# A change to a kernel

A Trainium2 kernel in Tile for eight cores. Each change is traced through the code before it is run; then its result is given, and at the end why.

## The inputs

From the reference program:

~~~python
kernel_name = 'mk_adaln_d1_jaxref_r8_4522d5'
~~~

The reference program's inputs, by name, type and shape, before any split over the cores:

~~~text
L0_attn_x: bfloat16 [4, 512, 128]
L0_attn_Wq: bfloat16 [128, 128]
L0_attn_bq: bfloat16 [128]
L0_attn_Wk: bfloat16 [128, 128]
L0_attn_bk: bfloat16 [128]
L0_attn_Wv: bfloat16 [128, 128]
L0_attn_bv: bfloat16 [128]
L0_attn_Wo: bfloat16 [128, 128]
L0_attn_bo: bfloat16 [128]
L0_attn_gamma: bfloat16 [128]
L0_attn_beta: bfloat16 [128]
L0_ffn_gate_w: bfloat16 [128, 8]
L0_ffn_gate_b: bfloat16 [8]
L0_ffn_w1: bfloat16 [8, 128, 512]
L0_ffn_b1: bfloat16 [8, 512]
L0_ffn_w2: bfloat16 [8, 512, 128]
L0_ffn_b2: bfloat16 [8, 128]
L0_ffn_ln_g: bfloat16 [128]
L0_ffn_ln_b: bfloat16 [128]
L0_c: bfloat16 [4, 128]
L0_wmod: bfloat16 [128, 768]
~~~

## The kernel

This version passes the check below.

~~~python
import numpy as np
import ml_dtypes
from concourse import mybir
import concourse.bass as bass
import concourse.tile as tile
F = mybir.ActivationFunctionType
A = mybir.AluOpType
ET = mybir.EngineType
BF = mybir.dt.bfloat16
F32 = mybir.dt.float32
GROUPS = [list(range(8))]
EPS = 1e-5
TEMP = 0.9
SCALE = 1.0 / float(np.sqrt(8.0))
NEG = -1.0e37
def input_shard_spec():
    return {
        "L0_attn_x": (("core_a", "core_b"), None, None),
        "L0_c": (("core_a", "core_b"), None),
    }
def _consts():
    p = np.arange(128)
    ident = np.eye(128)
    ones_v = np.zeros((128, 4, 32))
    for v in range(4):
        ones_v[:, v, 8 * v : 8 * v + 8] = 1.0
    qmask = np.zeros((128, 4))
    for v in range(4):
        qmask[:, v] = (p // 8) % 4 == v
    ind = np.zeros((128, 4, 128))
    for c in range(4):
        ind[c, c] = ind[32 + c, c] = 1.0
    return np.concatenate([ident, qmask, ones_v.reshape(128, 128), ind.reshape(128, 512)], axis=1)
def _masks():
    p = np.arange(128)
    kc, kp = p // 64, p % 64
    q = np.arange(64)
    return np.stack([np.where(2 * kp[:, None] + kc[:, None] <= 2 * q[None, :] + par, 0.0, NEG) for par in range(2)])
def kernel(tc, ins, outs):
    nc = tc.nc
    x, out = ins["L0_attn_x"], outs[0]
    w1, w2 = ins["L0_ffn_w1"], ins["L0_ffn_w2"]
    P = 128
    cst_np = _consts().astype(ml_dtypes.bfloat16)
    NCST = cst_np.shape[1]
    cst_d = nc.inline_tensor(cst_np, name="cst")
    msk_d = nc.inline_tensor(_masks().astype(ml_dtypes.bfloat16), name="msk")
    idf_d = nc.inline_tensor(np.eye(128, dtype=np.float32), name="idf")
    with (
        tc.sbuf_pool(name="c", bufs=1) as cp,
        tc.sbuf_pool(name="wk", bufs=2) as wk,
        tc.sbuf_pool(name="big", bufs=3) as bp,
        tc.psum_pool(name="ps", bufs=1) as pp,
        tc.manual_schedule(engines={ET.PE, ET.Activation, ET.DVE, ET.Pool, ET.SP}),
    ):
        spare = []
        def ps_S():
            if spare:
                spare.append(spare.pop(0))
                return spare[-1]
            return pp.tile([P, 1024], F32, name="S", tag="S", bufs=2)
        def ps_m(shape, dt=F32, name="m"):
            return pp.tile(shape, dt, name=name, tag="m", bufs=2)
        held = []
        def ps_acc(i):
            return held[i] if held else pp.tile([P, 512], F32, name="po", tag=("O", "Sm")[i], bufs=1)
        def sb(shape, dt, name):
            return cp.tile(shape, dt, name=name)
        fin = [sb([P, 128], BF, f"fin{t}") for t in range(2)]
        every = [sb([P, 8, 128], BF, f"every{t}") for t in range(2)]
        xa = sb([P, 2, 256], BF, "xa")
        cst = sb([P, NCST], BF, "cst")
        ccol = sb([P, 1], BF, "ccol")
        bq = sb([P, 1], F32, "bq")
        mask = sb([P, 64], BF, "mask")
        wq, wkk, wv, wo = (sb([P, 128], BF, n) for n in ("wq", "wkk", "wv", "wo"))
        wmod = sb([P, 768], BF, "wmod")
        bv = sb([P, 128], BF, "bv")
        rows = sb([P, 4, 128], BF, "rows")
        bo = sb([1, 128], BF, "bo")
        gwf = sb([P, 8], F32, "gwf")
        gbr = sb([P, 8], F32, "gbr")
        b1t = sb([36, 4, 128], BF, "b1t")
        b2 = sb([8, 128], BF, "b2")
        w1s = sb([P, 8, 512], BF, "w1s")
        w2s = sb([P, 8, 4, 128], BF, "w2s")
        idf = sb([P, 128], F32, "idf")
        xo = sb([P, 2, 128], BF, "xo")
        def rowb(name):
            return ins[name][:].partition_broadcast(P)
        def colv(ap):
            return ap.rearrange("(p o) -> p o", o=1)
        nc.scalar.preload_act_table_set("natural_log_exp_and_others")
        nc.sync.dma_start(out=xa[:], in_=x[0].rearrange("(h p c) d -> p h (c d)", h=2, c=2))
        nc.scalar.dma_start(out=ccol[:], in_=colv(ins["L0_c"][0, :]))
        nc.scalar.dma_start(out=wmod[:], in_=ins["L0_wmod"][:, :])
        nc.scalar.dma_start(out=cst[:, 0:260], in_=cst_d[:, 0:260])
        pid_sp = nc.sync.partition_id()
        par_sp = pid_sp % 2
        nc.sync.dma_start(out=mask[:].unsqueeze(1), in_=msk_d.rearrange("r k q -> k r q")[:, bass.ds(par_sp, 1), :])
        nc.gpsimd.dma_start(out=wkk[:], in_=ins["L0_attn_Wk"][:, :])
        nc.gpsimd.dma_start(out=wq[:], in_=ins["L0_attn_Wq"][:, :])
        nc.gpsimd.dma_start(out=bq[:], in_=colv(ins["L0_attn_bq"][:]))
        nc.gpsimd.dma_start(out=wv[:], in_=ins["L0_attn_Wv"][:, :])
        nc.gpsimd.dma_start(out=bv[:], in_=rowb("L0_attn_bv"))
        nc.sync.dma_start(out=rows[:, 0, :], in_=rowb("L0_attn_gamma"))
        nc.sync.dma_start(out=rows[:, 1, :], in_=rowb("L0_attn_beta"))
        xv = x[0].rearrange("(t p r) d -> p t r d", t=2, r=2)
        nc.sync.dma_start(out=xo[:].unsqueeze(2), in_=xv[:, :, bass.ds(par_sp, 1), :])
        nc.sync.dma_start(out=wo[:], in_=ins["L0_attn_Wo"][:, :])
        nc.sync.dma_start(out=bo[:], in_=ins["L0_attn_bo"][:].rearrange("(o d) -> o d", o=1))
        nc.sync.dma_start(out=w1s[:], in_=w1[:, :, :].rearrange("e d f -> d e f"))
        nc.sync.dma_start(out=cst[0:36, 260:], in_=cst_d[0:36, 260:])
        b1v = ins["L0_ffn_b1"][:, :].rearrange("(g h) (c p) -> h c g p", h=2, c=4)
        for hh in range(2):
            nc.sync.dma_start(out=b1t[32 * hh : 32 * hh + 4], in_=b1v[hh])
        nc.sync.dma_start(out=idf[:], in_=idf_d[:, :])
        nc.sync.dma_start(out=b2[:], in_=ins["L0_ffn_b2"][:, :])
        nc.gpsimd.dma_start(out=gwf[:], in_=ins["L0_ffn_gate_w"][:, :])
        nc.gpsimd.dma_start(out=gbr[:], in_=rowb("L0_ffn_gate_b"))
        nc.sync.dma_start(out=rows[:, 2, :], in_=rowb("L0_ffn_ln_g"))
        nc.sync.dma_start(out=rows[:, 3, :], in_=rowb("L0_ffn_ln_b"))
        nc.sync.dma_start(out=w2s[:], in_=w2[:, :, :].rearrange("e (c p) d -> p e c d", c=4))
        ident = cst[:, 0:128]
        qmask = cst[:, 128:132]
        onesv = cst[:, 132:260].rearrange("p (v m) -> p v m", v=4)
        ind = cst[:, 260:772]
        dz = sb([P, 512], BF, "dz")
        nc.vector.memset(dz[:], 0.0)
        epst = sb([P, 1], F32, "epst")
        nc.vector.memset(epst[:], EPS)
        vz = sb([P, 4, 544], BF, "vz")
        nc.vector.memset(vz[:], 0.0)
        onec = sb([P, 1], BF, "onec")
        nc.vector.memset(onec[:], 1.0)
        sel = sb([P, 16, 128], F32, "sel")
        ones = sb([1, 128], BF, "ones")
        nc.vector.memset(ones[:], 1.0)
        zt = [sb([P, 128], BF, f"zt{t}") for t in range(2)]
        mhalf = sb([P, 2], F32, "mhalf")
        nc.vector.memset(mhalf[:], -0.5)
        warm = pp.tile([P, 512], F32, name="warm", tag="O", bufs=1)
        def dummy(n):
            for _ in range(n):
                nc.tensor.matmul(warm[:], dz[:, 0:128], dz[:], start=True, stop=True)
        pid_pe = nc.tensor.partition_id()
        par_pe = pid_pe % 2
        dummy(6)
        def ln_stats(src, n, tag):
            st = wk.tile([P, n, 6], F32, name="st" + tag)
            for i in range(n):
                nc.vector.bn_stats(st[:, i, :], src(i))
            return st
        def ln_aggr(st, n, tag):
            mv = wk.tile([P, n, 2], F32, name="mv" + tag)
            for i in range(n):
                nc.vector.bn_aggr(mv[:, i, :], st[:, i, :])
            return mv
        def ln_rows(src, n, tag):
            return ln_aggr(ln_stats(src, n, tag), n, tag)
        def rstd_act(mv, n, tag):
            ln = wk.tile([P, n], F32, name="ln" + tag)
            rs = wk.tile([P, n], F32, name="rs" + tag)
            nc.scalar.activation(ln[:], mv[:, :, 1], F.Ln, bias=epst[:])
            nc.scalar.activation(rs[:], ln[:], F.Exp, scale=-0.5)
            return rs
        def rstd_pool(mv, n, tag):
            rs = wk.tile([P, n], F32, name="rs" + tag)
            ve = wk.tile([P, n], F32, name="ve" + tag)
            nc.vector.tensor_scalar(ve[:], mv[:, :, 1], EPS, None, op0=A.add)
            nc.gpsimd.tensor_tensor(rs[:], ve[:], mhalf[:, 0:n], op=A.pow)
            return rs
        hT = sb([P, 2, 2, 2, 64], BF, "hT")
        kT = sb([P, 2, 2, 128], BF, "kT")
        qT = sb([P, 4, 2, 128], BF, "qT")
        cf = sb([P, 4], F32, "cf")
        silu = sb([P, 1], BF, "silu")
        modc = sb([P, 4], F32, "modc")
        pm = ps_m([P, 4], name="pm")
        sa, ca1, sbc, cb1 = (modc[:, i : i + 1] for i in range(4))
        def xrow(h):
            return lambda i: xa[:, h, 128 * i : 128 * i + 128]
        def z_op(z, h, mv, rs):
            for i in range(2):
                nc.vector.tensor_scalar(z[:, i, :], xrow(h)(i), mv[:, i, 0:1], rs[:, i : i + 1], op0=A.subtract, op1=A.mult)
        nc.scalar.activation(cf[:, 0:1], ccol[:], F.Exp, scale=-1.0)
        mv0 = ln_rows(xrow(0), 2, "a0")
        nc.vector.tensor_scalar(cf[:, 1:2], cf[:, 0:1], 1.0, None, op0=A.add)
        rs0 = rstd_act(mv0, 2, "a0")
        nc.vector.reciprocal(cf[:, 2:3], cf[:, 1:2])
        nc.vector.tensor_tensor(silu[:], ccol[:], cf[:, 2:3], op=A.mult)
        for i, ch in enumerate((0, 1, 3, 4)):
            nc.tensor.matmul(pm[:, i : i + 1], wmod[:, 128 * ch : 128 * ch + 128], silu[:], start=True, stop=True)
        z0 = wk.tile([P, 2, 128], BF, name="z")
        z_op(z0, 0, mv0, rs0)
        nc.vector.tensor_copy(modc[:, 0::2], pm[:, 0::2])
        nc.vector.tensor_scalar(modc[:, 1::2], pm[:, 1::2], 1.0, None, op0=A.add)
        def h_half(h, z):
            pt = ps_m([P, 2, 128], BF, name="pt")
            for i in range(2):
                nc.tensor.transpose(pt[:, i, :], z[:, i, :], ident)
            nc.vector.tensor_scalar(
                hT[:, h].rearrange("d j c i -> d c j i"), pt[:].rearrange("d c (j i) -> d c j i", j=2), ca1, sa, op0=A.mult, op1=A.add
            )
        def fill(ap, k, start=True):
            for i in range(k):
                nc.tensor.matmul(ap, dz[:, 0:128], dz[:, 0 : ap.shape[-1]], start=start and i == 0, stop=True, skip_group_check=True)
        pk1 = []
        def k_half(h, eng, k=0):
            pk = ps_m([P, 256], name="pk")
            fill(pk[:], k)
            nc.tensor.matmul(pk[:], wkk[:], hT[:, h].rearrange("d j c i -> d (j c i)"), start=True, stop=True)
            if eng is None:
                pk1.append(pk)
            elif eng == "act":
                nc.scalar.activation(kT[:, h].rearrange("d c p -> d (c p)"), pk[:], F.Copy)
            else:
                nc.vector.tensor_copy(kT[:, h].rearrange("d c p -> d (c p)"), pk[:])
        def q_half(h):
            pq = ps_m([P, 128], name="pq")
            hv = hT[:, h].rearrange("d j c i -> d j (c i)")
            nc.tensor.matmul(pq[:].rearrange("e (j i) -> e j i", j=2), wq[:], hv[:, :, bass.ds(par_pe * 64, 64)], start=True, stop=True)
            nc.vector.scalar_tensor_tensor(
                qT[:, :, h, :],
                pq[:].unsqueeze(1).to_broadcast([P, 4, 128]),
                bq[:],
                qmask.unsqueeze(2).to_broadcast([P, 4, 128]),
                op0=A.add,
                op1=A.mult,
            )
        def v_half(h):
            pv = ps_m([P, 2, 128], name="pv")
            for i in range(2):
                nc.tensor.matmul(pv[:, i, :], hT[:, h, i].rearrange("d c i -> d (c i)"), wv[:], start=True, stop=True)
            for i in range(2):
                dst = vz[:, 2 * h + i, :].rearrange("p (v x) -> p v x", x=136)[:, :, 0:128].rearrange("p v (g m) -> p v g m", g=4)[:, :, :, 0:8]
                nc.vector.tensor_tensor(
                    dst,
                    pv[:, i, :].rearrange("p (g v d) -> p v g d", g=4, v=4),
                    bv[:].rearrange("p (g v d) -> p v g d", g=4, v=4),
                    op=A.add,
                )
        vzm = vz[:, :, 0:512].rearrange("p j (v g m) -> p j v g m", v=4, g=4)
        st1 = wk.tile([P, 2, 6], F32, name="sta1")
        nc.vector.bn_stats(st1[:, 0, :], xrow(1)(0))
        h_half(0, z0)
        dummy(1)
        nc.vector.bn_stats(st1[:, 1, :], xrow(1)(1))
        mv1 = ln_aggr(st1, 2, "a1")
        k_half(0, "act")
        q_half(0)
        steps = [(t, j, gp) for t in range(2) for j in range(2 + 2 * t) for gp in range(2)]
        S_of, P_of, O_of = {}, {}, {}
        def width(t, j):
            return 64 if j == 2 * t + 1 else 128
        def alloc_S(n):
            t, j, gp = steps[n]
            w = width(t, j)
            diag = j >= 2 * t
            S = ps_S()
            if w == 128:
                Sv = S[:].rearrange("k (g v q) -> k g v q", g=2, v=4)
            else:
                Sv = S[:].rearrange("k (g x) -> k g x", g=2)[:, :, 0:256].rearrange("k g (v q) -> k g v q", v=4)
            if diag:
                for g2 in range(2):
                    nc.tensor.matmul(
                        Sv[:, g2, :, 0:64], ident, mask[:].unsqueeze(1).to_broadcast([P, 4, 64]), start=True, stop=False, skip_group_check=True
                    )
            S_of[n] = Sv
        def emit_S(n):
            t, j, gp = steps[n]
            w = width(t, j)
            q0 = 128 - w
            diag = j >= 2 * t
            if n not in S_of:
                alloc_S(n)
            Sv = S_of[n]
            for g2 in range(2):
                g = 2 * gp + g2
                lh = kT[32 * g : 32 * g + 32, j // 2, j % 2, :]
                nc.tensor.matmul(Sv[:, g2], lh, qT[32 * g : 32 * g + 32, :, t, q0:], start=not diag, stop=True, skip_group_check=True)
        def emit_exp(n):
            t, j, gp = steps[n]
            w = width(t, j)
            pT = bp.tile([P, 2, 4, w], BF, name="pT", tag=f"pT{w}", bufs=6)
            nc.scalar.activation(pT[:], S_of.pop(n), F.Exp, scale=SCALE)
            P_of[n] = pT
        def emit_PV(t, j, n, vs=range(4)):
            w = width(t, j)
            q0 = 128 - w
            if j == 0 and 0 in vs:
                O_of[t] = (ps_acc(0), ps_acc(1))
            po, psm = O_of[t]
            pts = [P_of[n - 1], P_of[n]]
            last = j == 2 * t + 1
            for v in vs:
                st = j == 0 and v == 0
                en = last and v == 3
                for g in range(4):
                    nc.tensor.matmul(
                        po[32 * g : 32 * g + 32, q0:128], vzm[:, j, v, g, :], pts[g // 2][:, g % 2, v, :], start=st, stop=en, skip_group_check=True
                    )
                for g in range(4):
                    nc.tensor.matmul(
                        psm[32 * g : 32 * g + 32, q0:128], onesv[:, v, :], pts[g // 2][:, g % 2, v, :], start=st, stop=en, skip_group_check=True
                    )
        G1 = sb([P, 128], F32, "G1")
        B1 = sb([P, 128], F32, "B1")
        G3 = sb([P, 128], F32, "G3")
        B3 = sb([P, 128], F32, "B3")
        xb = sb([P, 2, 128], F32, "xb")
        x1 = sb([P, 2, 128], F32, "x1")
        x1b = sb([P, 2, 128], F32, "x1b")
        pg = sb([P, 2, 8], F32, "pg")
        pgT = sb([8, 2, 128], BF, "pgT")
        acc = [sb([P, 128], F32, f"acc{t}") for t in range(2)]
        accb = [sb([P, 128], F32, f"accb{t}") for t in range(2)]
        sg = sb([P, 2, 128], F32, "sg")
        gg = sb([P, 2, 128], F32, "gg")
        gr = sb([P, 2, 128], F32, "gr")
        silub = sb([P, 128], BF, "silub")
        silo = sb([P, 128], BF, "silo")
        def mod_rows_a():
            nc.gpsimd.tensor_tensor(cf[:, 3:4], ccol[:], cf[:, 2:3], op=A.mult)
            nc.gpsimd.tensor_copy(silub[:], cf[:, 3:4].to_broadcast([P, 128]))
            nc.gpsimd.tensor_tensor(silo[:], cf[:, 3:4].to_broadcast([P, 128]), silub[:], op=A.subtract)
        def mod_rows_b():
            pr = ps_m([P, 2, 128], name="pr")
            for i, ch in enumerate((2, 5)):
                nc.tensor.matmul(pr[:, i, :], silub[:], wmod[:, 128 * ch : 128 * ch + 128], start=True, stop=False)
                nc.tensor.matmul(pr[:, i, :], silo[:], wmod[:, 128 * ch : 128 * ch + 128], start=False, stop=True)
            nc.vector.tensor_copy(gr[:], pr[:])
        def clamp_lo(i):
            g, s_, o = gr[:, i, :], sg[:, i, :], gg[:, i, :]
            nc.gpsimd.tensor_scalar(s_, g, 0.0, 0.5, op0=A.is_ge, op1=A.subtract)
            nc.gpsimd.tensor_tensor(o, g, s_, op=A.mult)
        def clamp_hi(i):
            s_, o = sg[:, i, :], gg[:, i, :]
            nc.gpsimd.tensor_scalar(o, o, 0.125, 4.0, op0=A.max, op1=A.mult)
            nc.gpsimd.tensor_tensor(o, o, s_, op=A.mult)
        def mod_rows_c():
            clamp_lo(0)
            clamp_hi(0)
            nc.gpsimd.tensor_tensor(G1[:], gg[:, 0, :], rows[:, 0, :], op=A.mult)
            nc.gpsimd.tensor_tensor(B1[:], gg[:, 0, :], rows[:, 1, :], op=A.mult)
            for t in range(2):
                nc.gpsimd.tensor_tensor(xb[:, t, :], xo[:, t, :], B1[:], op=A.add)
        def mod_rows_d():
            nc.gpsimd.tensor_tensor(G3[:], gg[:, 1, :], rows[:, 2, :], op=A.mult)
            nc.gpsimd.tensor_tensor(B3[:], gg[:, 1, :], rows[:, 3, :], op=A.mult)
        rr = [sb([P, 128], F32, f"rr{t}") for t in range(2)]
        py_of, oT_of = {}, {}
        def norm(t, first=False):
            po, psm = O_of[t]
            oT_of[t] = wk.tile([P, 128], BF, name="oT")
            if t == 0:
                po_s, sm_s = wk.tile([P, 128], F32, name="po_s"), wk.tile([P, 128], F32, name="sm_s")
                nc.vector.tensor_copy(sm_s[:], psm[:, 0:128])
                nc.vector.tensor_copy(po_s[:], po[:, 0:128])
                if first:
                    nc.vector.tensor_copy(kT[:, 1].rearrange("d c p -> d (c p)"), pk1[0][:])
                nc.vector.reciprocal(rr[t][:], sm_s[:])
                po = po_s
            else:
                lns = wk.tile([P, 128], F32, name="lns")
                nc.scalar.activation(lns[:], psm[:, 0:128], F.Ln)
                nc.scalar.activation(rr[t][:], lns[:], F.Exp, scale=-1.0)
            nc.vector.tensor_tensor(oT_of[t][:], po[:, 0:128], rr[t][:], op=A.mult)
        lgs = [sb([P, 8], F32, f"lg{t}") for t in range(2)]
        nbs = [sb([P, 1], F32, f"nb{t}") for t in range(2)]
        def post(t, first=False):
            norm(t, first)
            yield
            py = ps_m([P, 128], name="py")
            nc.tensor.matmul(py[:], ones[:], bo[:], start=True, stop=False)
            nc.tensor.matmul(py[:], oT_of[t][:], wo[:], start=False, stop=True)
            yield
            mv = ln_rows(lambda i: py[:], 1, "y")
            rs = rstd_pool(mv, 1, "y")
            ty = wk.tile([P, 128], F32, name="ty")
            nc.vector.scalar_tensor_tensor(ty[:], py[:], mv[:, 0, 0:1], G1[:], op0=A.subtract, op1=A.mult)
            yield
            nc.vector.scalar_tensor_tensor(x1[:, t, :], ty[:], rs[:], xb[:, t, :], op0=A.mult, op1=A.add)
            mv = ln_rows(lambda i: x1[:, t, :], 1, "x")
            rs = rstd_pool(mv, 1, "x")
            yield
            z2 = wk.tile([P, 128], F32, name="z2")
            nc.vector.tensor_scalar(z2[:], x1[:, t, :], mv[:, 0, 0:1], rs[:], op0=A.subtract, op1=A.mult)
            yield
            pz = ps_m([P, 128], name="pz")
            nc.tensor.transpose(pz[:], z2[:], idf[:])
            yield
            nc.vector.tensor_scalar(zt[t][:], pz[:], cb1, sbc, op0=A.mult, op1=A.add)
            h2 = wk.tile([P, 128], F32, name="h2")
            nc.vector.tensor_scalar(h2[:], pz[:], cb1, sbc, op0=A.mult, op1=A.add)
            yield
            pl = ps_m([P, 8], name="pl")
            nc.tensor.matmul(pl[:], h2[:], gwf[:], start=True, stop=True)
            yield
            lg, nb = lgs[t], nbs[t]
            nc.vector.tensor_tensor(lg[:], pl[:], gbr[:], op=A.add)
            top = wk.tile([P, 8], F32, name="top")
            nc.vector.max(top[:], lg[:])
            th = wk.tile([P, 8], F32, name="th")
            nc.vector.tensor_scalar(nb[:], top[:, 0:1], top[:, 1:2], -0.5 / TEMP, op0=A.add, op1=A.mult)
            yield
            nc.scalar.activation(th[:], lg[:], F.Tanh, bias=nb[:], scale=1.0 / TEMP)
            yield
            nc.vector.tensor_scalar(th[:], th[:], 0.5, 0.5, op0=A.mult, op1=A.add)
            nc.vector.scalar_tensor_tensor(pg[:, t, :], lg[:], top[:, 1:2], th[:], op0=A.is_ge, op1=A.mult)
            yield
            ppg = ps_m([8, 128], name="ppg")
            nc.tensor.transpose(ppg[:], pg[:, t, :], idf[:])
            nc.vector.tensor_copy(pgT[:, t, :], ppg[:])
            pb = ps_m([P, 128], name="pb")
            nc.tensor.matmul(pb[:], pgT[:, t, :], b2[:], start=True, stop=True)
            yield
            nc.vector.tensor_tensor(acc[t][:], pb[:], acc[t][:], op=A.add)
        H_of, G_of, Y_of, T_of, A_of = {}, {}, {}, {}, {}
        def bias(t, ep):
            S = ps_S()
            Sv = S[:].rearrange("f (e c q) -> f e c q", e=2, c=4)
            for e2 in range(2):
                r0 = 32 * e2
                nc.tensor.matmul(
                    Sv[:, e2].rearrange("f c q -> f (c q)"), b1t[r0 : r0 + 4, ep, :], ind[r0 : r0 + 4, :], start=True, stop=False, skip_group_check=True
                )
            H_of[t, ep] = Sv
            T_of[t, ep] = S
        def main(t, ep):
            Sv = H_of[t, ep]
            for e2 in range(2):
                e = 2 * ep + e2
                for c in range(4):
                    nc.tensor.matmul(
                        Sv[:, e2, c, :], w1s[:, e, 128 * c : 128 * c + 128], zt[t][:], start=False, stop=True, skip_group_check=True
                    )
        def ffn1(t, ep):
            bias(t, ep)
            main(t, ep)
        def gelu(t, ep):
            G = bp.tile([P, 2, 4, 128], BF, name="G", tag="G", bufs=8)
            Sv = H_of.pop((t, ep))
            if (t, ep) == (1, 3):
                for e2 in range(2):
                    nc.scalar.activation(G[:, e2], Sv[:, e2], F.Gelu)
            else:
                nc.scalar.activation(G[:], Sv, F.Gelu)
            G_of[t, ep] = G
        def ffn2(t, ep):
            G = G_of.pop((t, ep))
            pfa = ps_acc(ep % 2)
            pf = pfa[:, 0:256].rearrange("p (e d) -> p e d", e=2)
            A_of[ep % 2] = pfa
            for e2 in range(2):
                e = 2 * ep + e2
                for c in range(4):
                    nc.tensor.matmul(pf[:, e2, :], G[:, e2, c, :], w2s[:, e, c, :], start=c == 0, stop=c == 3)
            Y_of[t, ep] = pf
        def combine(t, ep):
            pf = Y_of.pop((t, ep))
            for e2 in range(2):
                e = 2 * ep + e2
                o = accb[t] if e in (1, 3, 5) else acc[t]
                if ep == 0:
                    nc.vector.tensor_scalar(o[:], pf[:, e2, :], pg[:, t, e : e + 1], None, op0=A.mult)
                else:
                    nc.vector.scalar_tensor_tensor(o[:], pf[:, e2, :], pg[:, t, e : e + 1], o[:], op0=A.mult, op1=A.add)
        def merge(t):
            nc.vector.tensor_tensor(acc[t][:], accb[t][:], acc[t][:], op=A.add)
        fin_of = {}
        def finish_a(t):
            mv = ln_rows(lambda i: acc[t][:], 1, "f")
            rs = rstd_pool(mv, 1, "f")
            tf = wk.tile([P, 128], F32, name="tf")
            nc.vector.scalar_tensor_tensor(tf[:], acc[t][:], mv[:, 0, 0:1], G3[:], op0=A.subtract, op1=A.mult)
            fin_of[t] = (tf, rs)
        def finish_b(t):
            tf, rs = fin_of.pop(t)
            nc.vector.scalar_tensor_tensor(fin[t][:], tf[:], rs[:], x1b[:, t, :], op0=A.mult, op1=A.add)
        def finish(t):
            finish_a(t)
            finish_b(t)
        ov = out[:, :, :].rearrange("b (t p r) d -> t p b (r d)", t=2, r=2)
        def gather(t):
            with tc.collective(replica_groups=GROUPS, shared_outs=[every[t][:]], sems=1, stream=t) as cc:
                cc.remote_dma_broadcast_einops(every[t][:], fin[t][:], remote_sem=cc.sems[0], repeat="R p f -> S p R f")
                cc.wait_inc(cc.sems[0], 16, acquire=[every[t][:]])
            nc.sync.dma_start(out=ov[t], in_=every[t][:].rearrange("p (b r) d -> p b (r d)", b=4))
        okt = [sb([P, 2, 128], BF, f"ok{t}") for t in range(2)]
        flag = sb([1, 1], mybir.dt.int32, "flag")
        def check_rows(t, c0=0, c1=128):
            nc.gpsimd.tensor_scalar(okt[t][:, 0, c0:c1], rr[t][:, c0:c1], 1e-30, None, op0=A.is_ge)
            nc.gpsimd.tensor_scalar(okt[t][:, 1, c0:c1], rr[t][:, c0:c1], 1e30, None, op0=A.is_le)
        def check_sum():
            pc = ps_m([1, 128], name="pc")
            for i in range(4):
                nc.tensor.matmul(pc[:], onec[:], okt[i // 2][:, i % 2, :], start=i == 0, stop=i == 3)
            yield
            nc.vector.tensor_reduce(flag[:], pc[:], axis=mybir.AxisListType.X, op=A.min)
        def exact_attention(t):
            mx = cp.tile([P, 16], F32, name="mx", tag="mx", bufs=1)
            nc.vector.memset(mx[:], NEG)
            own = [n for n in range(len(steps)) if steps[n][0] == t]
            for n in own:
                _, j, gp = steps[n]
                w = width(t, j)
                emit_S(n)
                Sv = S_of.pop(n)
                sc = cp.tile([P, 2, 4, 128], F32, name="sc", tag="sc", bufs=1)
                if w < 128:
                    nc.vector.memset(sc[:], NEG)
                nc.vector.tensor_copy(sc[:, :, :, 128 - w :], Sv)
                for g2 in range(2):
                    pq = ps_m([P, 4, 128], name="pq")
                    for v in range(4):
                        nc.tensor.transpose(pq[:, v, :], sc[:, g2, v, :], idf[:])
                    m4 = wk.tile([P, 4], F32, name="m4")
                    nc.vector.tensor_reduce(m4[:], pq[:], axis=mybir.AxisListType.X, op=A.max)
                    mh = mx[:, 8 * gp + 4 * g2 : 8 * gp + 4 * g2 + 4]
                    nc.vector.tensor_tensor(mh, mh, m4[:], op=A.max)
            nc.vector.tensor_scalar(mx[:], mx[:], -1.0, None, op0=A.mult)
            pq = ps_m([16, 128], name="pq")
            nc.tensor.transpose(pq[:], mx[:], idf[:])
            mxT = cp.tile([P, 128], F32, name="mxT", tag="mxT", bufs=1)
            nc.vector.memset(mxT[:], 0.0)
            nc.vector.tensor_copy(mxT[0:16, :], pq[:])
            for n in own:
                _, j, gp = steps[n]
                q0 = 128 - width(t, j)
                emit_S(n)
                for i in range(8):
                    h = 8 * gp + i
                    nc.tensor.matmul(
                        S_of[n][:, i // 4, i % 4, :], sel[:, h, :], mxT[:, q0:], start=False, stop=True, skip_group_check=True
                    )
                emit_exp(n)
                if gp == 1:
                    emit_PV(t, j, n)
        gens = {}
        def adv(t, k=1):
            if t not in gens:
                gens[t] = post(t)
            for _ in range(k):
                next(gens[t], None)
        def x1b_op(t):
            nc.gpsimd.tensor_tensor(x1b[:, t, :], x1[:, t, :], B3[:], op=A.add)
        ve1 = wk.tile([P, 2], F32, name="ve1")
        rs1 = wk.tile([P, 2], F32, name="rs1")
        nc.gpsimd.tensor_scalar(ve1[:], mv1[:, :, 1], EPS, None, op0=A.add)
        nc.gpsimd.tensor_tensor(rs1[:], ve1[:], mhalf[:], op=A.pow)
        mod_rows_a()
        alloc_S(0)
        v_half(0)
        emit_S(0)
        alloc_S(1)
        emit_S(1)
        z1 = wk.tile([P, 2, 128], BF, name="z")
        z_op(z1, 1, mv1, rs1)
        h_half(1, z1)
        def step(n):
            emit_exp(n)
            if n + 2 < len(steps):
                emit_S(n + 2)
        def more(k):
            pw = ps_m([P, 512], name="pw")
            fill(pw[:], k)
        dummy(1)
        emit_exp(0)
        emit_S(2)
        q_half(1)
        mod_rows_b()
        step(1)
        step(2)
        emit_PV(0, 0, 1)
        mod_rows_c()
        step(3)
        emit_PV(0, 1, 3)
        k_half(1, None)
        step(4)
        gens[0] = post(0, True)
        adv(0)
        v_half(1)
        step(5)
        emit_PV(1, 0, 5)
        step(6)
        clamp_lo(1)
        adv(0)
        adv(0)
        clamp_hi(1)
        step(7)
        emit_PV(1, 1, 7)
        adv(0)
        mod_rows_d()
        step(8)
        adv(0)
        step(9)
        emit_PV(1, 2, 9)
        emit_exp(10)
        adv(0)
        adv(0)
        check_rows(0)
        emit_exp(11)
        emit_PV(1, 3, 11)
        adv(1)
        nc.scalar.preload_act_table_set("gelu_and_others")
        bias(0, 0)
        main(0, 0)
        check_rows(1)
        adv(1)
        adv(0)
        gelu(0, 0)
        bias(0, 1)
        main(0, 1)
        adv(1)
        adv(0)
        adv(0)
        gelu(0, 1)
        cs = check_sum()
        next(cs)
        more(1)
        x1b_op(0)
        bias(0, 2)
        main(0, 2)
        adv(1)
        adv(0)
        next(cs, None)
        gelu(0, 2)
        adv(1)
        bias(0, 3)
        main(0, 3)
        adv(1)
        gelu(0, 3)
        adv(1)
        bias(1, 0)
        flag_v = nc.values_load(flag[0:1, 0:1], engines=(ET.PE, ET.Activation, ET.DVE, ET.Pool, ET.SP), min_val=0, max_val=512)
        spare.extend([T_of[0, 3], T_of[1, 0]])
        held.extend([ps_acc(0), ps_acc(1)])
        def ffn_tail(fast):
            gelu(1, 0)
            adv(1)
            bias(1, 1)
            main(1, 1)
            adv(1)
            adv(1)
            gelu(1, 1)
            if fast:
                ffn2(0, 0)
                adv(0)
                combine(0, 0)
                ffn2(0, 1)
                combine(0, 1)
            adv(1)
            bias(1, 2)
            main(1, 2)
            gelu(1, 2)
            if fast:
                adv(0)
                ffn2(0, 2)
                combine(0, 2)
                merge(0)
                ffn2(0, 3)
                combine(0, 3)
                finish_a(0)
            x1b_op(1)
            bias(1, 3)
            main(1, 3)
            gelu(1, 3)
            adv(1)
            ffn2(1, 0)
            combine(1, 0)
            if fast:
                finish_b(0)
            adv(1)
            ffn2(1, 1)
            combine(1, 1)
            ffn2(1, 2)
            combine(1, 2)
            merge(1)
            ffn2(1, 3)
        with tc.If(flag_v >= 512, preferred_fallthrough_block=True) as cmp:
            main(1, 0)
            ffn_tail(True)
        with cmp.Else():
            nc.scalar.preload_act_table_set("natural_log_exp_and_others")
            nc.vector.memset(sel[:], 0.0)
            for h in range(16):
                nc.vector.tensor_copy(sel[0:16, h, :], idf[0:16, h : h + 1].to_broadcast([16, 128]))
            for t in range(2):
                exact_attention(t)
                gens[t] = post(t)
                adv(t, 7)
                x1b_op(t)
                if t == 0:
                    nc.scalar.preload_act_table_set("gelu_and_others")
                    adv(0, 4)
                    for ep in range(4):
                        ffn1(0, ep)
                        gelu(0, ep)
                        ffn2(0, ep)
                        combine(0, ep)
                        if ep == 2:
                            merge(0)
                    adv(0, 9)
                    finish(0)
                    nc.scalar.preload_act_table_set("natural_log_exp_and_others")
            nc.scalar.preload_act_table_set("gelu_and_others")
            ffn1(1, 0)
            ffn_tail(False)
        gather(0)
        combine(1, 3)
        finish(1)
        gather(1)
~~~

## The check

Each version is built for the chip and then run in the instruction-level simulator with its race detector on. The run must end, and the outputs must be finite and agree with the reference within bounds. A version can fail by a data race, a semaphore race, a deadlock, NaN or inf, wrong values, a read of memory that it has not written, or a refusal by the build. The simulator fills memory that was never written with NaN and refuses most reads of bytes that still belong to an earlier tile. Tile gives a tile its slot at its first write; tiles of one tag take their slots in the order in which the code first writes them, while other ready work may be reordered; a deadlock over slots is found when the kernel is built. The race detector takes semaphore waits and drains, with what follows from them, as order. Queue order serves between TensorE's matmuls and transposes, except in the row-tile case below; on another engine it does not order a compute instruction's write after an earlier compute instruction's read, whatever the distance. It also counts as data races, when nothing orders them, two engines on one PSUM bank and 32-partition quadrant, reads included; two matmuls from different row tiles of one tiling mode into one bank and quadrant; and two Pool instructions in which different Q7 cores both read or both write the same 16 partitions, the cores being counted from each operand's start partition. A wait on an engine's compute instruction covers its earlier compute instructions. Most reads of SBUF or PSUM bytes last written under another tensor's name are refused, padding included.

## Change 1, to the kernel above

~~~diff
--- before.py
+++ after.py
@@ -1,3 +1,4 @@
+from itertools import count
 import numpy as np
 import ml_dtypes
 from concourse import mybir
@@ -29,7 +30,7 @@
         qmask[:, v] = (p // 8) % 4 == v
     ind = np.zeros((128, 4, 128))
     for c in range(4):
-        ind[c, c] = ind[32 + c, c] = 1.0
+        ind[c::32, c] = 1.0
     return np.concatenate([ident, qmask, ones_v.reshape(128, 128), ind.reshape(128, 512)], axis=1)
 def _masks():
     p = np.arange(128)
@@ -59,11 +60,12 @@
                 spare.append(spare.pop(0))
                 return spare[-1]
             return pp.tile([P, 1024], F32, name="S", tag="S", bufs=2)
+        turn = count()
         def ps_m(shape, dt=F32, name="m"):
-            return pp.tile(shape, dt, name=name, tag="m", bufs=2)
+            return pp.tile(shape, dt, name=name, tag="ma" if held or next(turn) % 2 else "mb", bufs=1)
         held = []
         def ps_acc(i):
-            return held[i] if held else pp.tile([P, 512], F32, name="po", tag=("O", "Sm")[i], bufs=1)
+            return held[i % len(held)] if held else pp.tile([P, 512], F32, name="po", tag=("O", "Sm")[i], bufs=1)
         def sb(shape, dt, name):
             return cp.tile(shape, dt, name=name)
         fin = [sb([P, 128], BF, f"fin{t}") for t in range(2)]
@@ -80,7 +82,7 @@
         bo = sb([1, 128], BF, "bo")
         gwf = sb([P, 8], F32, "gwf")
         gbr = sb([P, 8], F32, "gbr")
-        b1t = sb([36, 4, 128], BF, "b1t")
+        b1t = sb([100, 2, 128], BF, "b1t")
         b2 = sb([8, 128], BF, "b2")
         w1s = sb([P, 8, 512], BF, "w1s")
         w2s = sb([P, 8, 4, 128], BF, "w2s")
@@ -110,9 +112,9 @@
         nc.sync.dma_start(out=wo[:], in_=ins["L0_attn_Wo"][:, :])
         nc.sync.dma_start(out=bo[:], in_=ins["L0_attn_bo"][:].rearrange("(o d) -> o d", o=1))
         nc.sync.dma_start(out=w1s[:], in_=w1[:, :, :].rearrange("e d f -> d e f"))
-        nc.sync.dma_start(out=cst[0:36, 260:], in_=cst_d[0:36, 260:])
-        b1v = ins["L0_ffn_b1"][:, :].rearrange("(g h) (c p) -> h c g p", h=2, c=4)
-        for hh in range(2):
+        nc.sync.dma_start(out=cst[0:100, 260:], in_=cst_d[0:100, 260:])
+        b1v = ins["L0_ffn_b1"][:, :].rearrange("(g h) (c p) -> h c g p", h=4, c=4)
+        for hh in range(4):
             nc.sync.dma_start(out=b1t[32 * hh : 32 * hh + 4], in_=b1v[hh])
         nc.sync.dma_start(out=idf[:], in_=idf_d[:, :])
         nc.sync.dma_start(out=b2[:], in_=ins["L0_ffn_b2"][:, :])
@@ -413,6 +415,7 @@
             ppg = ps_m([8, 128], name="ppg")
             nc.tensor.transpose(ppg[:], pg[:, t, :], idf[:])
             nc.vector.tensor_copy(pgT[:, t, :], ppg[:])
+            yield
             pb = ps_m([P, 128], name="pb")
             nc.tensor.matmul(pb[:], pgT[:, t, :], b2[:], start=True, stop=True)
             yield
@@ -422,9 +425,9 @@
             S = ps_S()
             Sv = S[:].rearrange("f (e c q) -> f e c q", e=2, c=4)
             for e2 in range(2):
-                r0 = 32 * e2
+                r0 = 32 * (2 * (ep % 2) + e2)
                 nc.tensor.matmul(
-                    Sv[:, e2].rearrange("f c q -> f (c q)"), b1t[r0 : r0 + 4, ep, :], ind[r0 : r0 + 4, :], start=True, stop=False, skip_group_check=True
+                    Sv[:, e2].rearrange("f c q -> f (c q)"), b1t[r0 : r0 + 4, ep // 2, :], ind[r0 : r0 + 4, :], start=True, stop=False, skip_group_check=True
                 )
             H_of[t, ep] = Sv
             T_of[t, ep] = S
@@ -450,7 +453,7 @@
             G_of[t, ep] = G
         def ffn2(t, ep):
             G = G_of.pop((t, ep))
-            pfa = ps_acc(ep % 2)
+            pfa = ps_acc(((1, 2, 0)[ep % 3] if t else ep) + 2 if held else ep % 2)
             pf = pfa[:, 0:256].rearrange("p (e d) -> p e d", e=2)
             A_of[ep % 2] = pfa
             for e2 in range(2):
@@ -606,12 +609,12 @@
         adv(1)
         nc.scalar.preload_act_table_set("gelu_and_others")
         bias(0, 0)
+        bias(0, 1)
         main(0, 0)
         check_rows(1)
         adv(1)
         adv(0)
         gelu(0, 0)
-        bias(0, 1)
         main(0, 1)
         adv(1)
         adv(0)
@@ -619,8 +622,9 @@
         gelu(0, 1)
         cs = check_sum()
         next(cs)
+        x1b_op(0)
         more(1)
-        x1b_op(0)
+        ffn2(0, 0)
         bias(0, 2)
         main(0, 2)
         adv(1)
@@ -629,14 +633,15 @@
         gelu(0, 2)
         adv(1)
         bias(0, 3)
+        adv(1)
         main(0, 3)
-        adv(1)
         gelu(0, 3)
         adv(1)
+        combine(0, 0)
         bias(1, 0)
         flag_v = nc.values_load(flag[0:1, 0:1], engines=(ET.PE, ET.Activation, ET.DVE, ET.Pool, ET.SP), min_val=0, max_val=512)
         spare.extend([T_of[0, 3], T_of[1, 0]])
-        held.extend([ps_acc(0), ps_acc(1)])
+        held.extend([ps_acc(1), pp.tile([P, 512], F32, name="pfm", tag="mb", bufs=1), A_of[0]])
         def ffn_tail(fast):
             gelu(1, 0)
             adv(1)
@@ -646,11 +651,10 @@
             adv(1)
             gelu(1, 1)
             if fast:
-                ffn2(0, 0)
                 adv(0)
-                combine(0, 0)
                 ffn2(0, 1)
                 combine(0, 1)
+                adv(0)
             adv(1)
             bias(1, 2)
             main(1, 2)
@@ -663,9 +667,9 @@
                 ffn2(0, 3)
                 combine(0, 3)
                 finish_a(0)
-            x1b_op(1)
             bias(1, 3)
             main(1, 3)
+            x1b_op(1)
             gelu(1, 3)
             adv(1)
             ffn2(1, 0)
@@ -675,6 +679,7 @@
             adv(1)
             ffn2(1, 1)
             combine(1, 1)
+            adv(1)
             ffn2(1, 2)
             combine(1, 2)
             merge(1)
~~~

### Trace

1. The diff, in order.
 - `count` is imported.
 - `ind[c::32, c]` sets rows c, 32+c, 64+c and 96+c.
 - `ps_m` changes from tag "m" with two slots to "mb"/"ma" in turn with one slot each, and to "ma" only once `held` is filled.
 - `ps_acc` takes `i % len(held)`.
 - `b1t` becomes [100,2,128] with four loads, and the `cst` load takes rows 0:100.
 - `post` gains a yield between `ppg` and `pb`.
 - `bias` uses r0 in {0,32,64,96} and `ep // 2`.
 - `ffn2` picks among three accumulators.
 - `bias(0, 1)`, `x1b_op(0)`, `x1b_op(1)` and one `adv(1)` move. `ffn2(0, 0)` and `combine(0, 0)` move before the If.
 - `held` becomes a new "Sm" tile, a new "mb" tile `pfm` and `A_of[0]`.
 - `ffn_tail` gains one `adv(0)` and one `adv(1)`.

2. Does the bias layout still pick the right expert? The view `"(g h) (c p) -> h c g p"` with h=4 gives e = 4g+h, g in 0..1. `bias` wants e = 2ep+e2, so h = 2*(ep%2)+e2 and g = ep//2. For ep=3, e2=1: r0=96, index 1, so e = 4+3 = 7, which is right. For ep=1, e2=0: r0=64, index 0, e=2. Rows 96..99 are the last of `b1t`, and `cst[0:100, 260:]` covers the same rows of `ind`. Row 96+c holds a one for chunk c. Every row read is loaded under its own name. Start partition 96 is also used by `kT[96:128]`, and the Trainium skill on TensorE gives 0/32/64/96 as the tile positions.

3. Do different row tiles meet in one bank? `Sv[:, e2]` is 512 fp32, one bank, so the two e2 land in separate banks. `bias(0,0)` takes the S slot of step 10 and `bias(0,1)` that of step 11. The latter bank held row tiles 2 and 3 from `emit_S(11)`, and both slots are reused only after `emit_exp(10)` and `emit_exp(11)` have read them, which are semaphore edges. `main` has K=128, a different tiling mode, and follows its bias in queue order. Later, `bias(0,2)` with row tiles 0 and 1 follows `gelu(0,0)`'s read. `bias(1,1)` goes to `T_of[0,3]` after `gelu(0,3)`. On the Else path the unread `bias(1,0)` keeps r0 = 0 and 32 as before, and the first exact step on that tile uses the same row tiles, 0 and 32, in the same banks. No such pair is left unordered.

4. Can strict alternation deadlock where a two-slot pool did not? Pre-held tiles by turn: 0 pm(mb), 1 pt(ma), 2 pk(mb), 3 pq(ma), 4 pv(mb), 5 pt(ma), 6 pq(mb), 7 pr(ma), 8 pk1(mb), 9 pv(ma), 10 py0(mb), 11 pz0(ma), 12 py1(mb), 13 pl0(ma), 14 pc(mb), 15 pw(ma), 16 pz1(mb).
 Tile 10 needs 8, read in `norm(0, True)` before it. Tile 12 needs 10, read in segment 3 of post(0). Tile 14 needs 12, read by `adv(1)` segment 3 before `check_sum`. Tile 15 needs 13, read by segment 9 before. Tile 16 needs 14, read by `next(cs, None)` before. Then `pfm` needs 16, read by `adv(1)` segment 7 ahead of the If. Each reader precedes the next taker in code order.

5. After the fill only "ma" remains for `ps_m`. Fast branch: pl1 is written in segment 8 and read in segment 9. ppg0 is copied at once, then pb0 is written by the added `adv(0)`. The `adv(1)` that follows is segment 11, with no PSUM tile. The next `adv(0)` (segment 14) reads pb0. Then come ppg1, copied, and pb1, written after `combine(1, 0)` and read by the added `adv(1)` after `combine(1, 1)`. At most one is live. In Else, `adv(0, 4)` and `adv(0, 9)` run segments 8 to 14 sequentially, and each `pq` is reduced or copied before the next. No cycle forms.

6. Do the segment counts still line up? `post` now has 14 segments. For t=0 the pre-If calls number 1+2+1+1+2+1+2+1 = 11, so `pg[:, 0]` (segment 11) is written before the moved `combine(0, 0)`. Fast runs 12, 13, 14, so `pb` is added to `acc[0]` before `merge(0)`. For t=1 seven calls precede the If, so `zt[1]` exists for `main(1, 0)`. `ffn_tail` makes seven more: 8, 9, 10, 11, 12, 13, 14. Segment 11 gives `pg[:, 1]` before `combine(1, 0)`, and 14 comes before `merge(1)`. In Else `adv(1, 7)` plus those seven also give 14.

7. Which accumulators are used? The argument list of `held.extend` is evaluated while `held` is empty, so `ps_acc(1)` makes a new Sm tile, and `A_of[0]` is the O tile of `ffn2(0, 0)`. The expression parses as `(... + 2) if held else ep % 2`. With `held` = [Sm, mb, O], t=0: ep 1→3%3=0, ep 2→1, ep 3→5%3=2, and in Else ep 0→2. For t=1: ep 0→0, 1→1, 2→2, 3→0. `combine(1, 3)` after the If therefore reads Sm whichever branch ran. Each reuse comes after the `combine` that read it: O is rewritten by `ffn2(0, 3)` after `combine(0, 0)`, and Sm by `ffn2(1, 3)` after `combine(1, 0)`.

8. Is the early `ffn2(0, 0)` safe? It needs the O slot of `O_of[1]`, read by DVE in `norm(1)` through the first `adv(1)`, earlier in code. It needs `G_of[0,0]`, written by `gelu(0, 0)`, also earlier, and `w2s`, a tracked load. PE then goes on to `bias(0, 2)`, which waits only for that gelu. In Else, `combine(0, ep)` at ep 0 overwrites `acc[0]` and `accb[0]` with `tensor_scalar`, so the early values do no harm. `emit_PV` there gets `held[0]` and `held[1]`, two distinct banks.

9. PSUM space: S 2×2 banks, O 1, Sm 1, ma 1, mb 1, in all 8. The Trainium skill on PSUM gives 8 banks per partition, so it fits exactly. `pfm` at 512 fp32 is one bank. `b1t` shrinks per partition.

10. The moved `x1b_op` calls: `x1[:, 0]` is written in segment 4 and `B3` in `mod_rows_d`, both earlier. `x1b_op(1)` still precedes `finish(1)`. Operands start at partition 0 and no new Pool operation is added.

11. Nothing found stands. The riskiest new access is the three-way rotation with a lone "ma" slot inside the branches. It is closed by the `adv(0)` after `gelu(1, 2)`, which reads `pb` before the next "ma" tile, and by `ffn2(1, 3)` resolving to `held[0]` on both paths. The forecast is a pass.

Verdict before the run: it passes the check (chance of passing: 88 in 100).

### Result

The version passed the check.

## Why change 1 passed

A near version deadlocked:

~~~text
concourse.bass_interp.DeadlockException: Deadlock detected!
Tile ppg_774 (needed by I-775, InstMatmult from kernel.py::416) is waiting for a slot of tag 'ma' of pool 'ps' (bufs=1); all of that tag's slots are held by pl_772.
If the tiles on a line above must be live at the same time, raise bufs= for their tag or give some of them another tag.
Core 0, ins I-776, InstTensorCopy from kernel.py::417 deadlocked waiting for instruction I-775, InstMatmult from kernel.py::416 to complete in instruction I-776
Core 0, ins I-778, InstMatmult from kernel.py::419 deadlocked waiting for instruction I-776, InstTensorCopy from kernel.py::417 to complete in instruction I-778
[cut]
~~~

From that version to this one:

~~~diff
--- before.py
+++ after.py
@@ -416,4 +416,5 @@
             nc.tensor.transpose(ppg[:], pg[:, t, :], idf[:])
             nc.vector.tensor_copy(pgT[:, t, :], ppg[:])
+            yield
             pb = ps_m([P, 128], name="pb")
             nc.tensor.matmul(pb[:], pgT[:, t, :], b2[:], start=True, stop=True)
@@ -453,5 +454,5 @@
         def ffn2(t, ep):
             G = G_of.pop((t, ep))
-            pfa = ps_acc(next(bank) if held else ep % 2)
+            pfa = ps_acc(((1, 2, 0)[ep % 3] if t else ep) + 2 if held else ep % 2)
             pf = pfa[:, 0:256].rearrange("p (e d) -> p e d", e=2)
             A_of[ep % 2] = pfa
@@ -472,5 +473,4 @@
         def merge(t):
             nc.vector.tensor_tensor(acc[t][:], accb[t][:], acc[t][:], op=A.add)
-        bank = count()
         fin_of = {}
         def finish_a(t):
@@ -646,6 +646,4 @@
             gelu(1, 0)
             adv(1)
-            if fast:
-                adv(0)
             bias(1, 1)
             main(1, 1)
@@ -654,7 +652,8 @@
             gelu(1, 1)
             if fast:
+                adv(0)
                 ffn2(0, 1)
+                combine(0, 1)
                 adv(0)
-                combine(0, 1)
             adv(1)
             bias(1, 2)
@@ -662,4 +661,5 @@
             gelu(1, 2)
             if fast:
+                adv(0)
                 ffn2(0, 2)
                 combine(0, 2)
@@ -672,4 +672,5 @@
             x1b_op(1)
             gelu(1, 3)
+            adv(1)
             ffn2(1, 0)
             combine(1, 0)
@@ -679,6 +680,6 @@
             ffn2(1, 1)
             combine(1, 1)
+            adv(1)
             ffn2(1, 2)
-            adv(1)
             combine(1, 2)
             merge(1)
~~~

Once `held` is filled, `ps_m` hands out only tag "ma", with `bufs=1`. A tile of that tag is safe if its reader stands in the code before the line that writes the next one.

The place where the near version broke is in the fast branch. `adv(1)` after `gelu(1, 0)` runs segment 8 of `post(1)`, where the matmul writes `pl`. The read of `pl`, by `nc.vector.tensor_tensor(lg[:], pl[:], gbr[:], op=A.add)`, is in segment 9. Here two more `adv(1)` calls follow `main(1, 1)`. The first `adv(0)`, which writes `ppg` as the twelfth segment of `post(0)`, comes only after `gelu(1, 1)`. The slot's reader is therefore ahead of its next taker.

The near version had `if fast:` / `adv(0)` straight after that first `adv(1)`. There `ppg_774` needs the "ma" slot, and the message says it is held by `pl_772`. The copy of `ppg`, I-776, waits for I-775. On DVE the read of `pl` stands behind that copy in code order, so the slot never comes free. Pairing `pl_772` with segment 8 of `post(1)` follows from the call counts.

The deciding rule comes from the code and the message: one slot, first writes in code order, and a manually scheduled reader placed on its engine behind an instruction that needs the next tile.

On a chip. No chip run of this version is shown, and a pass in the simulator leaves that open.

The trace in hindsight. The forecast was right. Step 5 decided it: with segment 8 writing `pl`, segment 9 reading it, and `ppg` of `post(0)` only afterwards, at most one "ma" tile is live. Step 6's counts, recounted, support this: 11 calls for t=0 and 7 for t=1 before the If, and 14 segments. Step 11 named the same slot as the riskiest access, but cited the `adv(0)` that reads `pb`; the near run broke earlier in the tag's order, where `ppg` of `post(0)` waits for `pl` of `post(1)`, which step 5 covers. The result settles the eight-bank PSUM total and, in the simulator, for the branch that the run took, the row-tile order of step 3. No step rested on left-out lines.

To carry over. When a PSUM tag is cut to one slot and two interleaved generators share it, list every tile of that tag in code order across both, and check that each tile's reader is issued before the next tile's first write.
